# First version of a hand-synchronised two-phase layer: pre-norm causal attention with rotary embedding, then a top-2 mixture of experts with a shared expert

A Trainium2 kernel in raw Bass, reviewed for correctness before it was run.

## The reference

~~~python
import numpy as np
import jax
import jax.numpy as jnp
def _softmax(x, axis=-1):
    return jax.nn.softmax(x, axis=axis)
def _gelu(x):
    return jax.nn.gelu(x, approximate=True)
def _silu(x):
    return jax.nn.silu(x)
def _sigmoid(x):
    return jax.nn.sigmoid(x)
def _layernorm(x, axis=-1, eps=1e-05):
    m = jnp.mean(x, axis=axis, keepdims=True)
    v = jnp.var(x, axis=axis, keepdims=True)
    return (x - m) / jnp.sqrt(v + eps)
def _scatter_add(tgt, idx, src, axis=0):
    return tgt.at[idx].add(src)
def _segment_sum(src, seg, n):
    return jax.ops.segment_sum(src, seg, n)
kernel_name = 'mk_seq_preln_d1_jaxref_r8_c5e590'
def setup_inputs(seed: int=0):
    np.random.seed(seed)
    _w = jnp.asarray
    def _L0_attn_setup():
        import jax, jax.numpy as jnp
        import numpy as np
        MIN_TIMESCALE = 1.0
        MAX_TIMESCALE = 10000.0
        def llama_rope(x):
            B, S, N, H = x.shape
            half = H // 2
            fraction = 2.0 * jnp.arange(0, half, dtype=jnp.float32) / H
            timescale = MIN_TIMESCALE * (MAX_TIMESCALE / MIN_TIMESCALE) ** fraction
            position = jnp.arange(S, dtype=jnp.float32)[None, :, None, None]
            sinusoid = position / timescale[None, None, None, :]
            sin, cos = (jnp.sin(sinusoid), jnp.cos(sinusoid))
            xr = x.astype(jnp.float32).reshape(B, S, N, half, 2)
            x1, x2 = (xr[..., 0], xr[..., 1])
            r1 = x1 * cos - x2 * sin
            r2 = x2 * cos + x1 * sin
            out = jnp.stack((r1, r2), axis=-1).reshape(B, S, N, H)
            return out.astype(x.dtype)
        key = jax.random.key(seed)
        kx, kq, kk, kv, ko = jax.random.split(key, 5)
        B, S, D, N, H = (4, 256, 256, 16, 128)
        x = jax.random.normal(kx, (B, S, D), dtype=jnp.float32)
        wq = jax.random.normal(kq, (D, N, H), dtype=jnp.float32) / np.sqrt(D)
        wk = jax.random.normal(kk, (D, N, H), dtype=jnp.float32) / np.sqrt(D)
        wv = jax.random.normal(kv, (D, N, H), dtype=jnp.float32) / np.sqrt(D)
        wo = jax.random.normal(ko, (N, H, D), dtype=jnp.float32) / np.sqrt(N * H)
        return {'x': x, 'wq': wq, 'wk': wk, 'wv': wv, 'wo': wo}
    _L0_attn_in = _L0_attn_setup()
    def _L0_ffn_setup():
        import jax, jax.numpy as jnp
        import numpy as np
        B, S, H = (2, 256, 256)
        E, I, K = (8, 176, 2)
        SHARED_I = 176 * 2
        def _moe_forward(hidden_states, gate_w, w1, w3, w2, sw1, sw3, sw2):
            x = hidden_states.reshape(-1, H)
            T = x.shape[0]
            logits = x @ gate_w.T
            scores = jax.nn.softmax(logits, axis=-1)
            topk_w, topk_idx = jax.lax.top_k(scores, K)
            topk_w = topk_w / jnp.sum(topk_w, axis=-1, keepdims=True)
            h = jnp.einsum('th,ehi->eti', x, w1)
            g = jnp.einsum('th,ehi->eti', x, w3)
            y_all = jnp.einsum('eti,eih->eth', jax.nn.silu(h) * g, w2)
            tok = jnp.arange(T)[:, None]
            y_sel = y_all[topk_idx, tok]
            y = jnp.sum(y_sel * topk_w[..., None], axis=1)
            shared = jax.nn.silu(x @ sw1) * (x @ sw3) @ sw2
            return (y + shared).reshape(hidden_states.shape)
        key = jax.random.key(seed)
        ks = jax.random.split(key, 8)
        s = 0.02
        return {'hidden_states': jax.random.normal(ks[0], (B, S, H), jnp.float32), 'gate_w': jax.random.normal(ks[1], (E, H), jnp.float32) * s, 'w1': jax.random.normal(ks[2], (E, H, I), jnp.float32) * s, 'w3': jax.random.normal(ks[3], (E, H, I), jnp.float32) * s, 'w2': jax.random.normal(ks[4], (E, I, H), jnp.float32) * s, 'sw1': jax.random.normal(ks[5], (H, SHARED_I), jnp.float32) * s, 'sw3': jax.random.normal(ks[6], (H, SHARED_I), jnp.float32) * s, 'sw2': jax.random.normal(ks[7], (SHARED_I, H), jnp.float32) * s}
    _L0_ffn_in = _L0_ffn_setup()
    _d = {'L0_attn_x': _L0_attn_in['x'], 'L0_attn_wq': _L0_attn_in['wq'], 'L0_attn_wk': _L0_attn_in['wk'], 'L0_attn_wv': _L0_attn_in['wv'], 'L0_attn_wo': _L0_attn_in['wo'], 'L0_ffn_gate_w': _L0_ffn_in['gate_w'], 'L0_ffn_w1': _L0_ffn_in['w1'], 'L0_ffn_w3': _L0_ffn_in['w3'], 'L0_ffn_w2': _L0_ffn_in['w2'], 'L0_ffn_sw1': _L0_ffn_in['sw1'], 'L0_ffn_sw3': _L0_ffn_in['sw3'], 'L0_ffn_sw2': _L0_ffn_in['sw2']}
    _x0 = _d['L0_attn_x']
    _d['L0_attn_x'] = jax.random.normal(jax.random.fold_in(jax.random.key(seed), 1), (8, 256, 256), dtype=_x0.dtype)
    del _x0
    return _d
def reference(L0_attn_x, L0_attn_wq, L0_attn_wk, L0_attn_wv, L0_attn_wo, L0_ffn_gate_w, L0_ffn_w1, L0_ffn_w3, L0_ffn_w2, L0_ffn_sw1, L0_ffn_sw3, L0_ffn_sw2):
    def _L0_attn_ref(x, wq, wk, wv, wo):
        import jax, jax.numpy as jnp
        import numpy as np
        MIN_TIMESCALE = 1.0
        MAX_TIMESCALE = 10000.0
        def llama_rope(x):
            B, S, N, H = x.shape
            half = H // 2
            fraction = 2.0 * jnp.arange(0, half, dtype=jnp.float32) / H
            timescale = MIN_TIMESCALE * (MAX_TIMESCALE / MIN_TIMESCALE) ** fraction
            position = jnp.arange(S, dtype=jnp.float32)[None, :, None, None]
            sinusoid = position / timescale[None, None, None, :]
            sin, cos = (jnp.sin(sinusoid), jnp.cos(sinusoid))
            xr = x.astype(jnp.float32).reshape(B, S, N, half, 2)
            x1, x2 = (xr[..., 0], xr[..., 1])
            r1 = x1 * cos - x2 * sin
            r2 = x2 * cos + x1 * sin
            out = jnp.stack((r1, r2), axis=-1).reshape(B, S, N, H)
            return out.astype(x.dtype)
        q = jnp.einsum('bsd,dnh->bsnh', x, wq)
        k = jnp.einsum('bsd,dnh->bsnh', x, wk)
        v = jnp.einsum('bsd,dnh->bsnh', x, wv)
        q = llama_rope(q)
        k = llama_rope(k)
        head_dim = q.shape[-1]
        q = q / jnp.sqrt(jnp.asarray(head_dim, q.dtype))
        S = q.shape[1]
        logits = jnp.einsum('bqnh,bknh->bnqk', q, k)
        causal = jnp.tril(jnp.ones((S, S), dtype=bool))
        logits = jnp.where(causal[None, None, :, :], logits, jnp.asarray(-1e+30, logits.dtype))
        probs = jax.nn.softmax(logits.astype(jnp.float32), axis=-1).astype(v.dtype)
        attn = jnp.einsum('bnqk,bknh->bqnh', probs, v)
        return jnp.einsum('bqnh,nhd->bqd', attn, wo)
    def _L0_ffn_ref(hidden_states, gate_w, w1, w3, w2, sw1, sw3, sw2):
        import jax, jax.numpy as jnp
        import numpy as np
        B, S, H = (2, 256, 256)
        E, I, K = (8, 176, 2)
        SHARED_I = 176 * 2
        def _moe_forward(hidden_states, gate_w, w1, w3, w2, sw1, sw3, sw2):
            x = hidden_states.reshape(-1, H)
            T = x.shape[0]
            logits = x @ gate_w.T
            scores = jax.nn.softmax(logits, axis=-1)
            topk_w, topk_idx = jax.lax.top_k(scores, K)
            topk_w = topk_w / jnp.sum(topk_w, axis=-1, keepdims=True)
            h = jnp.einsum('th,ehi->eti', x, w1)
            g = jnp.einsum('th,ehi->eti', x, w3)
            y_all = jnp.einsum('eti,eih->eth', jax.nn.silu(h) * g, w2)
            tok = jnp.arange(T)[:, None]
            y_sel = y_all[topk_idx, tok]
            y = jnp.sum(y_sel * topk_w[..., None], axis=1)
            shared = jax.nn.silu(x @ sw1) * (x @ sw3) @ sw2
            return (y + shared).reshape(hidden_states.shape)
        return _moe_forward(hidden_states, gate_w, w1, w3, w2, sw1, sw3, sw2)
    x = L0_attn_x
    x = x + _L0_attn_ref(_layernorm(x, axis=-1), L0_attn_wq, L0_attn_wk, L0_attn_wv, L0_attn_wo)
    x = x + _L0_ffn_ref(_layernorm(x, axis=-1), L0_ffn_gate_w, L0_ffn_w1, L0_ffn_w3, L0_ffn_w2, L0_ffn_sw1, L0_ffn_sw3, L0_ffn_sw2)
    return x
_drawn_inputs = setup_inputs
def setup_inputs(seed=0):
    import zlib
    import numpy as np
    out = dict(_drawn_inputs(seed))
    spreads = {}
    factors = {'L0_ffn_gate_w': 6.691,
     'L0_ffn_w1': 5.867,
     'L0_ffn_w3': 5.818,
     'L0_ffn_w2': 5.807,
     'L0_ffn_sw1': 2.949,
     'L0_ffn_sw3': 2.915,
     'L0_ffn_sw2': 2.91}
    for name, (base, spread) in spreads.items():
        noise = np.random.default_rng([zlib.crc32(name.encode()), seed]).standard_normal(out[name].shape)
        drawn = base * np.exp(spread * noise) if base else spread * noise
        out[name] = jnp.asarray(drawn.astype(out[name].dtype))
    for name, factor in factors.items():
        out[name] = (out[name] * factor).astype(out[name].dtype)
    return out
~~~

## The kernel

A first version; none has passed the check yet.

The kernel keeps the residual stream in SBUF and runs attention over 8 batches of 16 heads, then the expert layer over 16 token tiles. Both phases are software pipelines across five engines, ordered only by explicit semaphores. Every float32 product is split into high and low float32r parts and summed as three matmuls, to keep near-float32 accuracy at float32r speed. Routing uses ranks of the logits and a tanh form of the two-way softmax, and the routing weights are folded into the activations before one long down projection.

~~~python
from contextlib import ExitStack
import numpy as np
import concourse.bass as bass
from concourse import mybir
F32 = mybir.dt.float32
F32R = mybir.dt.float32r
ALU = mybir.AluOpType
ACT = mybir.ActivationFunctionType
AX = mybir.AxisListType
P = 128
B, S, D = 8, 256, 256
N, H = 16, 128
DC = D // P
ST = S // P
G, GH = 4, 4
GW = GH * H
NT = B * ST
E, I = 8, 176
SI = 2 * I
UW = 2 * I
AW = SI + E * I
NB = -(-AW // P)
TAIL = AW - (NB - 1) * P
EPS = 1e-5
MASKED = -1e30
SCALE = float(H) ** -0.5
BIG = 3.0e38
NSTAGE = 4
CH = 1024
def attention_phase(nc, x, wq, wk, wv, wo, cos_t, sin_t, mask_t, ident_t, resid):
    ctx = ExitStack()
    with ctx:
        def sb(name, shape, dt=F32):
            return ctx.enter_context(nc.sbuf_tensor(name, shape, dt))
        def ps(name, shape):
            return ctx.enter_context(nc.psum_tensor(name, shape, F32))
        def sem(name):
            return ctx.enter_context(nc.semaphore(name))
        wqk = [[sb(f"w{a}_{b}", [P, G, DC, GH, H], F32R) for b in ("hi", "lo")] for a in "qk"]
        wvs = [sb(f"wv_{b}", [P, G, DC, GW], F32R) for b in ("hi", "lo")]
        wos = [sb(f"wo_{b}", [P, N, D], F32R) for b in ("hi", "lo")]
        cosn = sb("cosn", [P, S])
        sinn = sb("sinn", [P, S])
        mask = sb("mask", [P, S])
        ident = sb("ident", [P, P])
        xn = sb("xn", [P, ST, D])
        xnt = [sb(f"xnt_{b}", [P, DC, S], F32R) for b in ("hi", "lo")]
        work = sb("work", [P, NSTAGE * CH])
        rope_cos = work[:, 0:2 * 512].rearrange("p (a c s) -> p a c s", a=2, c=2)
        rope_sin = work[:, 1024:2048].rearrange("p (a c s) -> p a c s", a=2, c=2)
        roped = work[:, 2048:3072].rearrange("p (a c s) -> p a c s", a=2, c=2)
        negs = [work[:, 3072 + 384 * a:3456 + 384 * a] for a in range(2)]
        prob = [sb(f"prob{a}", [P, 3 * P]) for a in range(2)]
        qkt = [[sb(f"qkt_{b}{a}", [P, 2, S], F32R) for b in ("hi", "lo")] for a in range(2)]
        vs = [[sb(f"v_{b}{a}", [P, ST, GW], F32R) for b in ("hi", "lo")] for a in range(2)]
        pts = [sb(f"pt_{b}", [P, 4, P], F32R) for b in ("hi", "lo")]
        att = [[sb(f"att_{b}{a}", [P, S], F32R) for b in ("hi", "lo")] for a in range(2)]
        stats = sb("stats", [P, ST, 6])
        mv = sb("mv", [P, ST, 2])
        vare = sb("vare", [P, ST])
        rstd = sb("rstd", [P, ST])
        mhalf = sb("mhalf", [P, ST])
        bias = sb("bias", [P, 2, ST])
        rsum = sb("rsum", [P, 2, ST])
        rinv = sb("rinv", [P, 2, ST])
        p_qk = [ps(f"p_qk{a}", [P, 2, S]) for a in range(2)]
        p_v = ps("p_v", [P, GW])
        p_s = [ps(f"p_s{a}", [P, ST, S]) for a in range(2)]
        p_t = ps("p_t", [P, 4, P])
        p_o = ps("p_o", [P, 2, S])
        p_y = ps("p_y", [P, ST, D])
        x_in = sem("x_in")
        tables_in = sem("tables_in")
        staged = [sem(f"staged{a}") for a in range(NSTAGE)]
        w_hi = sem("w_hi")
        w_lo = sem("w_lo")
        consts = sem("consts")
        stats_done = sem("stats_done")
        mv_done = sem("mv_done")
        vare_done = sem("vare_done")
        rstd_done = sem("rstd_done")
        xn_done = sem("xn_done")
        xnt_ps = sem("xnt_ps")
        xnt_hi = sem("xnt_hi")
        xnt_lo = sem("xnt_lo")
        resid_done = sem("resid_done")
        v_ps = sem("v_ps")
        v_hi = sem("v_hi")
        v_lo = sem("v_lo")
        qk_ps = sem("qk_ps")
        rope_mul = sem("rope_mul")
        rope_add = sem("rope_add")
        qkt_hi = sem("qkt_hi")
        qkt_lo = sem("qkt_lo")
        s_ps = sem("s_ps")
        max0 = sem("max0")
        max1 = sem("max1")
        exp0 = sem("exp0")
        exp1 = sem("exp1")
        inv_done = sem("inv_done")
        prob_done = sem("prob_done")
        pt_ps = sem("pt_ps")
        pt_hi = sem("pt_hi")
        pt_lo = sem("pt_lo")
        o_ps = sem("o_ps")
        o_hi = sem("o_hi")
        o_lo = sem("o_lo")
        y_ps = sem("y_ps")
        pieces = []
        for g in range(G):
            for m, w in enumerate((wq, wk)):
                src = w.rearrange("(c p) n h -> p c (n h)", p=P)[:, :, g * GW:(g + 1) * GW]
                pieces.append((src, wqk[m][0][:, g], wqk[m][1][:, g], True))
            src = wv.rearrange("(c p) n h -> p c (n h)", p=P)[:, :, g * GW:(g + 1) * GW]
            pieces.append((src, wvs[0][:, g], wvs[1][:, g], False))
        for g in range(G):
            src = wo.rearrange("n h d -> h n d")[:, g * GH:(g + 1) * GH, :]
            pieces.append((src, wos[0][:, g * GH:(g + 1) * GH], wos[1][:, g * GH:(g + 1) * GH], False))
        def piece_views(n):
            _, hi, lo, permuted = pieces[n]
            raw = work[:, (n % NSTAGE) * CH:(n % NSTAGE + 1) * CH]
            if permuted:
                view = "p c n (two j) -> p (c n) two j"
                return (raw.rearrange("p (m j two) -> p m two j", two=2, j=H // 2),
                        hi.rearrange(view, two=2), lo.rearrange(view, two=2))
            flat = "p a b -> p (a b)"
            return raw, hi.rearrange(flat), lo.rearrange(flat)
        block = ctx.enter_context(nc.Block())
        @block.sync
        def _(sp):
            x_t = x.rearrange("b (t p) d -> p (b t) d", p=P)
            sp.dma_start(resid[:, 0:ST, :], x_t[:, 0:ST, :]).then_inc(x_in, 16)
            for dst, src in ((ident, ident_t), (cosn, cos_t), (sinn, sin_t), (mask, mask_t)):
                sp.dma_start(dst[:, :], src).then_inc(tables_in, 16)
            for n, (src, _, _, _) in enumerate(pieces):
                if n >= NSTAGE:
                    sp.wait_ge(w_lo, n - NSTAGE + 1)
                dst = work[:, (n % NSTAGE) * CH:(n % NSTAGE + 1) * CH]
                a = src.shape[1]
                sp.dma_start(dst.rearrange("p (a b) -> p a b", a=a), src).then_inc(staged[n % NSTAGE], 16)
                if n == 6:
                    sp.dma_start(resid[:, ST:NT, :], x_t[:, ST:NT, :]).then_inc(x_in, 16)
        @block.tensor
        def _(pe):
            def three(out, lhs, rhs, start, stop, more=False):
                for n, (a, b) in enumerate(((1, 0), (0, 1), (0, 0))):
                    mm = pe.matmul(out, lhs[a], rhs[b], start=start and n == 0, stop=stop and n == 2,
                                   skip_group_check=more)
                return mm
            def transpose_xn(c0):
                pe.wait_ge(xn_done, c0 + 1)
                for c in range(DC):
                    for t in range(ST):
                        mm = pe.transpose(p_v[:, c * S + t * P:c * S + (t + 1) * P],
                                          xn[:, t, c * P:(c + 1) * P], ident[:, :])
                mm.then_inc(xnt_ps, 1)
            def project(j, h):
                g, n = h // GH, h % GH
                for m in range(2):
                    for c in range(DC):
                        w = [wqk[m][b][:, g, c, n] for b in range(2)]
                        mm = three(p_qk[h % 2][:, m, :], w, [xnt[b][:, c] for b in range(2)],
                                   c == 0, c == DC - 1)
                mm.then_inc(qk_ps, 1)
            def values(g, t):
                for c in range(DC):
                    mm = three(p_v[:, :], [xnt[b][:, c, t * P:(t + 1) * P] for b in range(2)],
                               [wvs[b][:, g, c] for b in range(2)], c == 0, c == DC - 1)
                mm.then_inc(v_ps, 1)
            def scores(h):
                a = h % 2
                for t in range(ST):
                    mm = three(p_s[a][:, t, :], [qkt[a][b][:, 0, t * P:(t + 1) * P] for b in range(2)],
                               [qkt[a][b][:, 1, :] for b in range(2)], True, True)
                mm.then_inc(s_ps, 1)
            def transpose_probs(h):
                a = h % 2
                for slot, src in ((2, 0), (3, P), (1, 2 * P)):
                    mm = pe.transpose(p_t[:, slot, :], prob[a][:, src:src + P], ident[:, :])
                mm.then_inc(pt_ps, 1)
            def attend(h):
                g, n = h // GH, h % GH
                for k in range(ST):
                    v = [vs[g % 2][b][:, k, n * H:(n + 1) * H] for b in range(2)]
                    pt = [pts[b][:, 2 * (1 - k):2 * (1 - k) + 2, :] for b in range(2)]
                    mm = three(p_o[:, h % 2, :], v, pt, k == 0, k == ST - 1)
                mm.then_inc(o_ps, 1)
            def output(h):
                a = h % 2
                for t in range(ST):
                    mm = three(p_y[:, t, :], [att[a][b][:, t * P:(t + 1) * P] for b in range(2)],
                               [wos[b][:, h, :] for b in range(2)], h == 0 and t == 0,
                               h == N - 1 and t == ST - 1, more=True)
                mm.then_inc(y_ps, 1)
            pe.wait_ge(tables_in, 64)
            transpose_xn(0)
            pe.wait_ge(w_lo, 3)
            pe.wait_ge(xnt_lo, 1)
            for h in range(3):
                if h == 2:
                    pe.wait_ge(rope_mul, 1)
                project(h, h)
                if h < 2:
                    if h:
                        pe.wait_ge(v_lo, h)
                    values(0, h)
            pe.wait_ge(qkt_lo, 1)
            scores(0)
            pe.wait_ge(w_lo, len(pieces))
            pe.wait_ge(consts, 2)
            with pe.Fori(0, B) as b:
                j0 = b * N
                for h in range(N):
                    pe.wait_ge(prob_done, j0 + h + 1)
                    transpose_probs(h)
                    pe.wait_ge(qkt_lo, j0 + h + 2)
                    scores((h + 1) % N)
                    last = h == N - 1
                    if h == 12:
                        pe.wait_ge(v_lo, b * 8 + 8)
                        transpose_xn(b + 1)
                    if h == 13:
                        pe.wait_ge(xnt_lo, b + 2)
                    project(None, (h + 3) % N)
                    if h % 2 == 1 and not last:
                        unit = 2 + h // 2
                        pe.wait_ge(v_lo, b * 8 + unit)
                        values((h // GH + 1) % G, (h // 2) % 2)
                    pe.wait_ge(pt_lo, j0 + h + 1)
                    if h % GH == 0:
                        pe.wait_ge(v_lo, b * 8 + 2 * (h // GH) + 2)
                    attend(h)
                    if last:
                        pe.wait_ge(v_lo, b * 8 + 9)
                        values(0, 1)
                    if h >= 1:
                        pe.wait_ge(o_lo, j0 + h)
                        if h == 1:
                            pe.wait_ge(resid_done, b + 1)
                        output(h - 1)
                    if last:
                        pe.wait_ge(o_lo, j0 + N)
                        output(h)
        @block.vector
        def _(dve):
            def norm_stats(first):
                for t in range(ST):
                    src = resid[:, first + t, :]
                    op = nc.vector.bn_stats(stats[:, t, :], src)
                op.then_inc(stats_done, 1)
            def norm_mv(c0):
                dve.wait_ge(stats_done, c0 + 1)
                dve.nop(nofuse=True)
                for t in range(ST):
                    op = nc.vector.bn_aggr(mv[:, t, :], stats[:, t, :])
                op.then_inc(mv_done, 1)
            def norm_x(c0, first):
                dve.wait_ge(rstd_done, c0 + 1)
                for t in range(ST):
                    op = nc.vector.tensor_scalar(xn[:, t, :], resid[:, first + t, :], mv[:, t, 0:1],
                                                 rstd[:, t:t + 1], ALU.subtract, ALU.mult)
                op.then_inc(xn_done, 1)
            def rope_cosines(h):
                a = h % 2
                c = cosn[:, None, :].to_broadcast([P, 2, S])
                nc.vector.tensor_tensor(rope_cos[:, a], p_qk[a][:, :, :], c, ALU.mult)
            def rope_sines(h):
                a = h % 2
                for lo, hi in ((0, 64), (64, 0)):
                    sn = sinn[lo:lo + 64, None, :].to_broadcast([64, 2, S])
                    op = nc.vector.tensor_tensor(rope_sin[lo:lo + 64, a], p_qk[a][hi:hi + 64, :, :], sn,
                                                 ALU.mult)
                op.then_inc(rope_mul, 1)
            def mask_and_max(h, t):
                a = h % 2
                if t == 0:
                    nc.vector.tensor_tensor_reduce(negs[a][:, 0:P], p_s[a][:, 0, 0:P], mask[:, P:2 * P], -SCALE, BIG,
                                                   ALU.add, ALU.min, bias[:, a, 0:1]).then_inc(max0, 1)
                else:
                    nc.vector.tensor_tensor_reduce(negs[a][:, P:3 * P], p_s[a][:, 1, :], mask[:, :], -SCALE, BIG,
                                                   ALU.add, ALU.min, bias[:, a, 1:2]).then_inc(max1, 1)
            def invert(h):
                nc.vector.reciprocal(rinv[:, h % 2, :], rsum[:, h % 2, :]).then_inc(inv_done, 1)
            def value_lo(u):
                a = (u // 2) % 2
                nc.vector.tensor_tensor(vs[a][1][:, u % 2, :], p_v[:, :], vs[a][0][:, u % 2, :],
                                        ALU.subtract).then_inc(v_lo, 1)
            def probs_lo():
                nc.vector.tensor_tensor(pts[1][:, 1:4, :], p_t[:, 1:4, :], pts[0][:, 1:4, :],
                                        ALU.subtract).then_inc(pt_lo, 1)
            def att_lo(h):
                a = h % 2
                nc.vector.tensor_tensor(att[a][1][:, :], p_o[:, a, :], att[a][0][:, :],
                                        ALU.subtract).then_inc(o_lo, 1)
            def xnt_low():
                nc.vector.tensor_tensor(xnt[1][:, :, :], p_v[:, :].rearrange("p (c s) -> p c s", c=DC),
                                        xnt[0][:, :, :], ALU.subtract).then_inc(xnt_lo, 1)
            nc.vector.memset(mhalf[:, :], -0.5).then_inc(resid_done, 1)
            nc.vector.memset(pts[0][:, 0, :].bitcast(F32), 0.0)
            nc.vector.memset(pts[1][:, 0, :].bitcast(F32), 0.0).then_inc(consts, 2)
            dve.wait_ge(x_in, 16)
            norm_stats(0)
            norm_mv(0)
            norm_x(0, 0)
            dve.wait_ge(xnt_hi, 1)
            xnt_low()
            for n in range(len(pieces)):
                raw, hi, lo = piece_views(n)
                dve.wait_ge(w_hi, n + 1)
                nc.vector.tensor_tensor(lo, raw, hi, ALU.subtract).then_inc(w_lo, 1)
            dve.wait_ge(w_lo, len(pieces))
            for h in range(3):
                dve.wait_ge(qk_ps, h + 1)
                if h == 2:
                    dve.wait_ge(rope_add, 1)
                rope_cosines(h)
                rope_sines(h)
                if h < 2:
                    dve.wait_ge(v_hi, h + 1)
                    value_lo(h)
            dve.wait_ge(s_ps, 1)
            mask_and_max(0, 0)
            mask_and_max(0, 1)
            dve.wait_ge(exp1, 1)
            invert(0)
            dve.wait_ge(x_in, 32)
            with dve.Fori(0, B) as b:
                j0 = b * N
                nxt = ((b + 1) % B) * ST
                for h in range(N):
                    last = h == N - 1
                    dve.wait_ge(pt_hi, j0 + h + 1)
                    probs_lo()
                    dve.wait_ge(s_ps, j0 + h + 2)
                    dve.nop(nofuse=True)
                    mask_and_max((h + 1) % N, 0)
                    mask_and_max((h + 1) % N, 1)
                    if h == 12:
                        dve.wait_ge(xnt_hi, b + 2)
                        xnt_low()
                    dve.wait_ge(qk_ps, j0 + h + 4)
                    dve.wait_ge(rope_add, j0 + h + 2)
                    rope_cosines((h + 3) % N)
                    dve.wait_ge(exp1, j0 + h + 2)
                    invert((h + 1) % N)
                    rope_sines((h + 3) % N)
                    if h % 2 == 1 and not last:
                        unit = (2 + h // 2) % 8
                        dve.wait_ge(v_hi, b * 8 + 3 + h // 2)
                        value_lo(unit)
                    dve.wait_ge(o_hi, j0 + h + 1)
                    att_lo(h)
                    if last:
                        dve.wait_ge(v_hi, b * 8 + 10)
                        value_lo(1)
                    if h == 6:
                        norm_stats(nxt)
                    if h == 7:
                        norm_mv(b + 1)
                    if h == 9:
                        norm_x(b + 1, nxt)
                dve.wait_ge(y_ps, j0 + N)
                nc.vector.tensor_tensor(resid[:, bass.ds(b * ST, ST), :], resid[:, bass.ds(b * ST, ST), :],
                                        p_y[:, :, :], ALU.add).then_inc(resid_done, 1)
        @block.scalar
        def _(act):
            def values_hi(u):
                a = (u // 2) % 2
                nc.scalar.copy(vs[a][0][:, u % 2, :], p_v[:, :]).then_inc(v_hi, 1)
            def qkt_high(h):
                a = h % 2
                nc.scalar.copy(qkt[a][0][:, :, :], roped[:, a]).then_inc(qkt_hi, 1)
            def exps(h, t):
                a = h % 2
                c = slice(0, P) if t == 0 else slice(P, 3 * P)
                nc.scalar.activation(prob[a][:, c], negs[a][:, c], ACT.Exp, bias=bias[:, a, t:t + 1], scale=-1.0,
                                     accum_out=rsum[:, a, t:t + 1]).then_inc((exp0, exp1)[t], 1)
            def normalise(h):
                a = h % 2
                nc.scalar.activation(prob[a][:, 0:P], prob[a][:, 0:P], ACT.Copy, scale=rinv[:, a, 0:1])
                nc.scalar.activation(prob[a][:, P:3 * P], prob[a][:, P:3 * P], ACT.Copy,
                                     scale=rinv[:, a, 1:2]).then_inc(prob_done, 1)
            def xnt_high():
                nc.scalar.copy(xnt[0][:, :, :], p_v[:, :].rearrange("p (c s) -> p c s", c=DC)).then_inc(xnt_hi, 1)
            act.wait_ge(xnt_ps, 1)
            xnt_high()
            for n in range(len(pieces)):
                raw, hi, lo = piece_views(n)
                act.wait_ge(staged[n % NSTAGE], 16 * (n // NSTAGE + 1))
                nc.scalar.copy(hi, raw).then_inc(w_hi, 1)
            for h in range(2):
                act.wait_ge(v_ps, h + 1)
                values_hi(h)
                act.wait_ge(rope_add, h + 1)
                qkt_high(h)
            for t in range(ST):
                act.wait_ge((max0, max1)[t], 1)
                exps(0, t)
            act.wait_ge(inv_done, 1)
            normalise(0)
            with act.Fori(0, B) as b:
                j0 = b * N
                for h in range(N):
                    last = h == N - 1
                    act.wait_ge(pt_ps, j0 + h + 1)
                    nc.scalar.copy(pts[0][:, 1:4, :], p_t[:, 1:4, :]).then_inc(pt_hi, 1)
                    for t in range(ST):
                        act.wait_ge((max0, max1)[t], j0 + h + 2)
                        exps((h + 1) % N, t)
                    if h == 12:
                        act.wait_ge(xnt_ps, b + 2)
                        act.wait_ge(qk_ps, j0 + N)
                        xnt_high()
                    act.wait_ge(rope_add, j0 + h + 3)
                    qkt_high((h + 2) % N)
                    act.wait_ge(inv_done, j0 + h + 2)
                    normalise((h + 1) % N)
                    if h % 2 == 1 and not last:
                        act.wait_ge(v_ps, b * 8 + 3 + h // 2)
                        values_hi((2 + h // 2) % 8)
                    act.wait_ge(o_ps, j0 + h + 1)
                    nc.scalar.copy(att[h % 2][0][:, :], p_o[:, h % 2, :]).then_inc(o_hi, 1)
                    if last:
                        act.wait_ge(v_ps, b * 8 + 10)
                        values_hi(1)
        @block.gpsimd
        def _(pool):
            def rsqrt(c0):
                pool.wait_ge(mv_done, c0 + 1)
                pool.nop(nofuse=True)
                nc.gpsimd.tensor_scalar(vare[:, :], mv[:, :, 1], EPS, 1.0, ALU.add, ALU.mult).then_inc(vare_done, 1)
                pool.wait_ge(vare_done, c0 + 1)
                nc.gpsimd.tensor_tensor(rstd[:, :], vare[:, :], mhalf[:, :], ALU.pow).then_inc(rstd_done, 1)
            def add(h):
                a = h % 2
                nc.gpsimd.tensor_tensor(roped[:, a], rope_cos[:, a], rope_sin[:, a], ALU.add).then_inc(rope_add, 1)
            def low(h):
                a = h % 2
                nc.gpsimd.tensor_tensor(qkt[a][1][:, :, :], roped[:, a], qkt[a][0][:, :, :],
                                        ALU.subtract).then_inc(qkt_lo, 1)
            rsqrt(0)
            for h in range(2):
                pool.wait_ge(rope_mul, h + 1)
                add(h)
                pool.wait_ge(qkt_hi, h + 1)
                low(h)
            with pool.Fori(0, B) as b:
                j0 = b * N
                for h in range(N):
                    pool.wait_ge(rope_mul, j0 + h + 3)
                    pool.wait_ge(qkt_lo, j0 + h + 1)
                    add((h + 2) % N)
                    pool.wait_ge(qkt_hi, j0 + h + 3)
                    low((h + 2) % N)
                    if h == 7:
                        rsqrt(b + 1)
def experts_phase(nc, gate_w, w1, w3, w2, sw1, sw3, sw2, ident_t, before_t, resid, out):
    ctx = ExitStack()
    with ctx:
        def sb(name, shape, dt=F32):
            return ctx.enter_context(nc.sbuf_tensor(name, shape, dt))
        def ps(name, shape):
            return ctx.enter_context(nc.psum_tensor(name, shape, F32))
        def sem(name):
            return ctx.enter_context(nc.semaphore(name))
        NU = E + 2
        UP = UW + E
        NR = E + 1
        ups = [sb(f"up_{b}", [P, NU, DC, UP], F32R) for b in ("hi", "lo")]
        downs = [sb(f"down_{b}", [P, NB, D], F32R) for b in ("hi", "lo")]
        stage = sb("stage", [P, NU, DC, UP])
        stage_d = sb("stage_d", [P, NB, D])
        ident = sb("ident2", [P, P])
        before = sb("before", [P, E, E])
        xn = sb("xn2", [P, D])
        xnt = [sb(f"xn2t_{b}", [P, DC, P], F32R) for b in ("hi", "lo")]
        silu = sb("silu", [P, 3, SI])
        acts = sb("acts", [P, NB * P])
        actt = [[sb(f"actt_{b}{a}", [P, 4, P], F32R) for b in ("hi", "lo")] for a in range(2)]
        stats = sb("stats2", [P, 6])
        mv = sb("mv2", [P, 2])
        vare = sb("vare2", [P, 1])
        rstd = sb("rstd2", [P, 1])
        mhalf = sb("mhalf2", [P, 1])
        logit = sb("logit", [P, E])
        top = sb("top", [P, 8])
        gap = sb("gap", [P, 1])
        th = sb("th", [P, 1])
        wtop = sb("wtop", [P, 2])
        above = sb("above", [P, E, E])
        equal = sb("equal", [P, E, E])
        rank = sb("rank", [P, E])
        wfirst = sb("wfirst", [P, E])
        wt = sb("wt", [P, E])
        p_u = [ps(f"p_u{a}", [P, 512]) for a in range(4)]
        p_x = ps("p_x", [P, DC, P])
        p_a = [ps(f"p_a{a}", [P, 4, P]) for a in range(2)]
        p_y = ps("p_y2", [P, D])
        consts_in = sem("consts_in")
        staged = [sem(f"staged_up{u}") for u in range(NU)]
        staged_d = sem("staged_d")
        w_hi = sem("w_hi2")
        w_lo = sem("w_lo2")
        stats_done = sem("stats2_done")
        mv_done = sem("mv2_done")
        vare_done = sem("vare2_done")
        rstd_done = sem("rstd2_done")
        xn_done = sem("xn2_done")
        xnt_ps = sem("xn2t_ps")
        xnt_hi = sem("xn2t_hi")
        xnt_lo = sem("xn2t_lo")
        gap_done = sem("gap_done")
        th_done = sem("th_done")
        router = sem("router")
        y_ps = sem("y2_ps")
        res_done = sem("res_done")
        stored = sem("stored")
        u_ps = sem("u_ps")
        silu_done = sem("silu_done")
        act_done = sem("act_done")
        a_ps = sem("a_ps")
        a_hi = sem("a_hi")
        a_lo = sem("a_lo")
        groups = [list(range(g, min(g + 4, NB))) for g in range(0, NB, 4)]
        NG = len(groups)
        rows = [P] * (NB - 1) + [TAIL]
        ready = [2 + max(0, -(-(min(g[-1] * P + P, AW) - SI - I) // I)) for g in groups]
        RS = 8
        def read_by(u):
            return (1, 2, 2)[u] if u < 3 else u
        def spans(g):
            n = len(groups[g])
            return [(0, n, P)] if g < NG - 1 or TAIL == P else [(0, n - 1, P), (n - 1, n, TAIL)]
        block = ctx.enter_context(nc.Block())
        @block.sync
        def _(sp):
            def up_src(w):
                return w.rearrange("(c p) i -> p c i", p=P)
            sp.dma_start(ident[:, :], ident_t).then_inc(consts_in, 16)
            sp.dma_start(before[:, :, :], before_t).then_inc(consts_in, 16)
            for u in range(NU):
                if u in (1, 2):
                    sp.dma_start(stage[:, u, :, 0:UW], up_src((sw1, sw3)[u - 1])).then_inc(staged[u], 32)
                else:
                    e = max(0, u - 2)
                    sp.dma_start(stage[:, u, :, 0:I], up_src(w1[e])).then_inc(staged[u], 16)
                    sp.dma_start(stage[:, u, :, I:UW], up_src(w3[e])).then_inc(staged[u], 16)
                if u == 0:
                    with nc.allow_non_contiguous_dma(reason="the router's 2048 weights, transposed"):
                        for c in range(DC):
                            sp.dma_start(stage[:, 0, c, UW:UP],
                                         gate_w[:, c * P:(c + 1) * P].rearrange("e p -> p e"))\
                              .then_inc(staged[0], 16)
            down_parts = 0
            for src, first, count in [(sw2, 0, SI)] + [(w2[e], SI + e * I, I) for e in range(E)]:
                done = 0
                while done < count:
                    blk, p0 = (first + done) // P, (first + done) % P
                    n = min(P - p0, count - done)
                    sp.dma_start(stage_d[p0:p0 + n, blk, :], src[done:done + n, :]).then_inc(staged_d, 16)
                    done += n
                    down_parts += 1
            assert down_parts == DOWN_PARTS
            out_t = out.rearrange("b (s p) d -> p (b s) d", p=P)
            with sp.Fori(0, NT) as t:
                sp.wait_ge(res_done, t + 2)
                sp.dma_start(out_t[:, bass.ds(t, 1), :], resid[:, bass.ds(t, 1), :]).then_inc(stored, 16)
            sp.wait_ge(stored, 16 * NT)
        @block.tensor
        def _(pe):
            def transpose_xn(tile):
                pe.wait_ge(xn_done, tile + 1)
                for c in range(DC):
                    mm = pe.transpose(p_x[:, c, :], xn[:, c * P:(c + 1) * P], ident[:, :])
                mm.then_inc(xnt_ps, 1)
            def up(u):
                w = UP if u == 0 else UW
                for c in range(DC):
                    for n, (a, b) in enumerate(((1, 0), (0, 1), (0, 0))):
                        mm = pe.matmul(p_u[u % 4][:, 0:w], xnt[a][:, c, :], ups[b][:, u, c, 0:w],
                                       start=c == 0 and n == 0, stop=c == DC - 1 and n == 2)
                mm.then_inc(u_ps, 1)
            def transpose_acts(t, g):
                pe.wait_ge(act_done, t * NR + ready[g])
                for k, blk in enumerate(groups[g]):
                    r = rows[blk]
                    mm = pe.transpose(p_a[g % 2][0:r, k, :], acts[:, blk * P:blk * P + r], ident[:, :])
                mm.then_inc(a_ps, 1)
            def down(t, g):
                pe.wait_ge(a_lo, t * NG + g + 1)
                for k, blk in enumerate(groups[g]):
                    r = rows[blk]
                    for n, (a, b) in enumerate(((1, 0), (0, 1), (0, 0))):
                        mm = pe.matmul(p_y[:, :], actt[g % 2][a][0:r, k, :], downs[b][0:r, blk, :],
                                       start=blk == 0 and n == 0, stop=blk == NB - 1 and n == 2)
                if g == NG - 1:
                    mm.then_inc(y_ps, 1)
            pe.wait_ge(consts_in, 32)
            transpose_xn(0)
            pe.wait_ge(xnt_lo, 1)
            for u in range(3):
                pe.wait_ge(w_lo, u + 1)
                up(u)
            pe.wait_ge(w_lo, NU + 1)
            with pe.Fori(0, NT) as t:
                for u in range(3, NU):
                    if u >= 4:
                        pe.wait_ge(act_done, t * NR + read_by(u - 4))
                    up(u)
                    if u == 4:
                        transpose_acts(t, 0)
                    if u == 5:
                        pe.wait_ge(res_done, t + 1)
                        down(t, 0)
                    if u == 7:
                        transpose_acts(t, 1)
                    if u == 8:
                        transpose_xn(t + 1)
                transpose_acts(t, 2)
                down(t, 1)
                pe.wait_ge(xnt_lo, t + 2)
                pe.wait_ge(act_done, t * NR + read_by(8))
                up(0)
                transpose_acts(t, 3)
                up(1)
                down(t, 2)
                up(2)
                down(t, 3)
        @block.vector
        def _(dve):
            def norm_stats(tile):
                nc.vector.bn_stats(stats[:, :], resid[:, bass.ds(tile, 1), :]).then_inc(stats_done, 1)
            def norm_mv(count):
                dve.wait_ge(stats_done, count)
                dve.nop(nofuse=True)
                nc.vector.bn_aggr(mv[:, :], stats[:, :]).then_inc(mv_done, 1)
            def norm_x(count, tile):
                dve.wait_ge(rstd_done, count)
                nc.vector.tensor_scalar(xn[:, :].rearrange("p (o d) -> p o d", o=1), resid[:, bass.ds(tile, 1), :], mv[:, 0:1],
                                        rstd[:, 0:1], ALU.subtract, ALU.mult).then_inc(xn_done, 1)
            def xnt_low(count):
                dve.wait_ge(xnt_hi, count)
                nc.vector.tensor_tensor(xnt[1][:, :, :], p_x[:, :, :], xnt[0][:, :, :],
                                        ALU.subtract).then_inc(xnt_lo, 1)
            def route(tile):
                base = tile * RS
                def step(k, op):
                    op.then_inc(router, 1)
                    dve.wait_ge(router, base + k)
                    if k == 1:
                        dve.nop(nofuse=True)
                dve.wait_ge(silu_done, tile * NR + 1)
                step(1, nc.vector.tensor_copy(logit[:, :], p_u[0][:, UW:UP]))
                step(2, nc.vector.max(top[:, :], logit[:, :]))
                nc.vector.tensor_tensor(gap[:, :], top[:, 0:1], top[:, 1:2], ALU.subtract).then_inc(gap_done, 1)
                other = logit[:, None, :].to_broadcast([P, E, E])
                own = logit[:, :, None].to_broadcast([P, E, E])
                nc.vector.tensor_tensor(above[:, :, :], other, own, ALU.is_gt)
                step(3, nc.vector.tensor_tensor(equal[:, :, :], other, own, ALU.is_equal))
                step(4, nc.vector.tensor_tensor(equal[:, :, :], equal[:, :, :], before[:, :, :], ALU.mult))
                step(5, nc.vector.tensor_tensor(above[:, :, :], above[:, :, :], equal[:, :, :], ALU.add))
                nc.vector.tensor_reduce(rank[:, :], above[:, :, :], AX.X, ALU.add)
                dve.wait_ge(th_done, tile + 1)
                nc.vector.tensor_scalar(wtop[:, 0:1], th[:, :], 0.5, 0.5, ALU.mult, ALU.add)
                step(6, nc.vector.tensor_scalar(wtop[:, 1:2], th[:, :], -0.5, 0.5, ALU.mult, ALU.add))
                nc.vector.tensor_scalar(wfirst[:, :], rank[:, :], 0.0, wtop[:, 0:1], ALU.is_equal, ALU.mult)
                step(7, nc.vector.tensor_scalar(wt[:, :], rank[:, :], 1.0, wtop[:, 1:2], ALU.is_equal, ALU.mult))
                step(8, nc.vector.tensor_tensor(wt[:, :], wt[:, :], wfirst[:, :], ALU.add))
            def expert_act(base, e):
                r = 1 if e == 0 else e + 2
                bank = p_u[0 if e == 0 else (e + 2) % 4]
                dve.wait_ge(silu_done, base + r)
                c = SI + e * I
                nc.vector.scalar_tensor_tensor(acts[:, c:c + I], silu[:, e % 2, 0:I], wt[:, e:e + 1], bank[:, I:UW],
                                               ALU.mult, ALU.mult).then_inc(act_done, 1)
            def shared_act(base, ubase):
                dve.wait_ge(silu_done, base + 2)
                dve.wait_ge(u_ps, ubase + 3)
                nc.vector.tensor_tensor(acts[:, 0:SI], silu[:, 2, :], p_u[2][:, 0:UW], ALU.mult).then_inc(act_done, 1)
            def acts_low(t, g):
                dve.wait_ge(a_hi, t * NG + g + 1)
                for lo, hi, r in spans(g):
                    op = nc.vector.tensor_tensor(actt[g % 2][1][0:r, lo:hi, :], p_a[g % 2][0:r, lo:hi, :],
                                                 actt[g % 2][0][0:r, lo:hi, :], ALU.subtract)
                op.then_inc(a_lo, 1)
            nc.vector.memset(mhalf[:, :], -0.5).then_inc(res_done, 1)
            norm_stats(0)
            norm_mv(1)
            norm_x(1, 0)
            xnt_low(1)
            for u in range(NU):
                w = UP if u == 0 else UW
                dve.wait_ge(w_hi, u + 1)
                nc.vector.tensor_tensor(ups[1][:, u, :, 0:w], stage[:, u, :, 0:w], ups[0][:, u, :, 0:w],
                                        ALU.subtract).then_inc(w_lo, 1)
            dve.wait_ge(w_hi, NU + 1)
            for lo, hi, r in ((0, NB - 1, P), (NB - 1, NB, TAIL)):
                op = nc.vector.tensor_tensor(downs[1][0:r, lo:hi, :], stage_d[0:r, lo:hi, :], downs[0][0:r, lo:hi, :],
                                             ALU.subtract)
            op.then_inc(w_lo, 1)
            dve.wait_ge(consts_in, 32)
            route(0)
            expert_act(0, 0)
            shared_act(0, 0)
            with dve.Fori(0, NT) as t:
                nxt = (t + 1) % NT
                for e in range(1, E):
                    expert_act(t * NR, e)
                    if e == 1:
                        norm_stats(nxt)
                    if e == 2:
                        norm_mv(t + 2)
                        acts_low(t, 0)
                    if e == 4:
                        norm_x(t + 2, nxt)
                    if e == 5:
                        acts_low(t, 1)
                xnt_low(t + 2)
                acts_low(t, 2)
                route(t + 1)
                expert_act(t * NR + NR, 0)
                acts_low(t, 3)
                shared_act(t * NR + NR, t * NU + NU)
                dve.wait_ge(y_ps, t + 1)
                tile = resid[:, bass.ds(t, 1), :]
                nc.vector.tensor_tensor(tile, tile, p_y[:, :].rearrange("p (o d) -> p o d", o=1),
                                        ALU.add).then_inc(res_done, 1)
        @block.scalar
        def _(act):
            def gate(base, ubase, e):
                u = 0 if e == 0 else e + 2
                act.wait_ge(u_ps, ubase + u + 1)
                nc.scalar.activation(silu[:, e % 2, 0:I], p_u[u % 4][:, 0:I], ACT.Silu).then_inc(silu_done, 1)
            def shared_gate(ubase):
                act.wait_ge(u_ps, ubase + 2)
                nc.scalar.activation(silu[:, 2, :], p_u[1][:, 0:UW], ACT.Silu).then_inc(silu_done, 1)
            def tanh(tile):
                act.wait_ge(gap_done, tile + 1)
                nc.scalar.activation(th[:, :], gap[:, :], ACT.Tanh, scale=0.5).then_inc(th_done, 1)
            def acts_high(t, g):
                act.wait_ge(a_ps, t * NG + g + 1)
                for lo, hi, r in spans(g):
                    op = nc.scalar.copy(actt[g % 2][0][0:r, lo:hi, :], p_a[g % 2][0:r, lo:hi, :])
                op.then_inc(a_hi, 1)
            def xnt_high(count):
                act.wait_ge(xnt_ps, count)
                nc.scalar.copy(xnt[0][:, :, :], p_x[:, :, :]).then_inc(xnt_hi, 1)
            xnt_high(1)
            for u in range(NU):
                w = UP if u == 0 else UW
                act.wait_ge(staged[u], 64 if u == 0 else 32)
                nc.scalar.copy(ups[0][:, u, :, 0:w], stage[:, u, :, 0:w]).then_inc(w_hi, 1)
            act.wait_ge(staged_d, 16 * DOWN_PARTS)
            for lo, hi, r in ((0, NB - 1, P), (NB - 1, NB, TAIL)):
                op = nc.scalar.copy(downs[0][0:r, lo:hi, :], stage_d[0:r, lo:hi, :])
            op.then_inc(w_hi, 1)
            gate(0, 0, 0)
            tanh(0)
            shared_gate(0)
            with act.Fori(0, NT) as t:
                for e in range(1, E):
                    if e >= 2:
                        act.wait_ge(act_done, t * NR + (1 if e == 2 else e))
                    gate(t * NR, t * NU, e)
                    if e == 2:
                        acts_high(t, 0)
                    if e == 5:
                        acts_high(t, 1)
                xnt_high(t + 2)
                acts_high(t, 2)
                act.wait_ge(act_done, t * NR + 8)
                gate(t * NR + NR, t * NU + NU, 0)
                tanh(t + 1)
                acts_high(t, 3)
                shared_gate(t * NU + NU)
        @block.gpsimd
        def _(pool):
            def rsqrt(count):
                pool.wait_ge(mv_done, count)
                pool.nop(nofuse=True)
                nc.gpsimd.tensor_scalar(vare[:, :], mv[:, 1:2], EPS, 1.0, ALU.add, ALU.mult).then_inc(vare_done, 1)
                pool.wait_ge(vare_done, count)
                nc.gpsimd.tensor_tensor(rstd[:, :], vare[:, :], mhalf[:, :], ALU.pow).then_inc(rstd_done, 1)
            rsqrt(1)
            with pool.Fori(0, NT) as t:
                rsqrt(t + 2)
DOWN_PARTS = sum((first + count - 1) // P - first // P + 1
                 for first, count in [(0, SI)] + [(SI + e * I, I) for e in range(E)])
def build(nc, x, wq, wk, wv, wo, gate_w, w1, w3, w2, sw1, sw3, sw2, cos_t, sin_t, mask_t, ident_t,
          before_t, out):
    with nc.sbuf_tensor("resid", [P, NT, D], F32) as resid:
        attention_phase(nc, x, wq, wk, wv, wo, cos_t, sin_t, mask_t, ident_t, resid)
        experts_phase(nc, gate_w, w1, w3, w2, sw1, sw3, sw2, ident_t, before_t, resid, out)
def shape_constants():
    fraction = (np.float32(2.0) * np.arange(H // 2, dtype=np.float32)) / np.float32(H)
    timescale = np.power(np.float32(10000.0), fraction, dtype=np.float32)
    angle = np.arange(S, dtype=np.float32)[None, :] / timescale[:, None]
    cos, sin = np.cos(angle).astype(np.float32), np.sin(angle).astype(np.float32)
    row, col = np.arange(P)[:, None], np.arange(P)[None, :]
    diagonal = np.where(col <= row, 0.0, MASKED)
    return {
        "cos_t": np.concatenate([cos, cos]),
        "sin_t": np.concatenate([-sin, sin]),
        "mask_t": np.concatenate([np.zeros((P, P)), diagonal], axis=1).astype(np.float32),
        "ident_t": np.eye(P, dtype=np.float32),
        "before_t": np.broadcast_to(np.tril(np.ones((E, E), np.float32), -1), (P, E, E)).copy(),
    }
_INS = ["L0_attn_x", "L0_attn_wq", "L0_attn_wk", "L0_attn_wv", "L0_attn_wo", "L0_ffn_gate_w", "L0_ffn_w1",
        "L0_ffn_w3", "L0_ffn_w2", "L0_ffn_sw1", "L0_ffn_sw3", "L0_ffn_sw2"]
def kernel(**inputs):
    import concourse.bacc as _bacc
    from concourse.bass_utils import run_bass_kernel_spmd as _run
    nc = _bacc.Bacc("TRN2", target_bir_lowering=False, num_devices=1)
    arrays, args = {}, []
    for name, a in [(n, inputs[n]) for n in _INS] + list(shape_constants().items()):
        a = np.ascontiguousarray(a)
        arrays[f"in_{name}"] = a
        args.append(nc.dram_tensor(f"in_{name}", a.shape, mybir.dt.from_np(a.dtype), kind="ExternalInput").ap())
    args.append(nc.dram_tensor("out_x", (B, S, D), F32, kind="ExternalOutput").ap())
    build(nc, *args)
    r = _run(nc, [arrays], core_ids=[0])
    return r.results[0]["out_x"]
~~~

## The check

The check is the build for the chip, then a run in the instruction-level simulator with its race detector on. The run must end, and the outputs must be finite and agree with the reference within bounds. The ways it can end:

A. it passes
B. a data race: two accesses to the same memory (SBUF, PSUM or DRAM) that nothing orders, a PSUM bank conflict among them
C. a semaphore race: a wait that different increments can meet, or an increment or clear that is not ordered with a wait and can change what the wait sees
D. deadlock or hang: instructions wait on each other for ever, whether the build finds the cycle, the simulator stops, or the run times out
E. NaN or inf turns up in an output or on the way
F. wrong values: finite, but they differ from the reference by more than the check allows
G. a read of memory that was never written or still holds another tile's data, or an access out of bounds
H. the build refuses the kernel: no space, an operand or instruction that the hardware rules do not allow, or a check of the builder such as low-precision accumulation
I. the chip stops the program with an error

## The review, before the run

**Space.** Attention uses about 204.8 KiB per partition: 128 of weights, 16 `resid`, 16 `work`, 16 `vs`, 8 `qkt`, and the rest. About 208 KiB is usable, so it fits narrowly. Its eight PSUM tensors are each a full 2 KiB. The expert phase also has eight, but `p_x` and `p_y2` are 1 KiB, so separation relies on bank-granular allocation.

**Staging.** Piece n waits for `w_lo >= n-3`, so each `work` slot is free and each `staged` semaphore has one DMA in flight. The second `x_in` DMA follows `w_lo >= 3`, which DVE reaches only after its wait for 16. `tables_in`, `consts_in` and `staged[0]` are waited on at their full totals.

**Attention, with J = 16b + h.**
- `p_qk`: `project(h+3)` follows `qkt_lo >= J+2`. That implies the rope of head h+1 has left the bank.
- `p_s`: `scores(h+1)` follows `prob_done >= J+1`, which is later than the max over head h-1.
- `p_t`, `pts`: ACT copies, then DVE subtracts after `pt_hi`. PE rewrites `p_t` only after `pt_lo` was waited on for `attend(h-1)`.
- `p_o`: both halves share a bank. `attend(h)` waits for `pt_lo >= J+1`, and DVE issues that `probs_lo` after `att_lo(h-1)`, so no reader remains.
- `p_v`: `v_lo` is 2 in the prologue plus 8 per batch. At h=12 it is 8b+8, exactly the wait. At h=15 the waits 8b+9 and `v_ps` 8b+10 also match.
- `xnt`: ACT waits for `qk_ps >= j0+N` before overwriting it, so `project(15)` has read the old copy. PE waits for `xnt_lo >= b+2` at h=13.
- `prob`, `rsum`, `rinv`, `negs`, `roped` and `att` have two copies each. Each reuse follows a wait covering the reader two heads back.
- `p_y`: one `start` at h=0, t=0 clears the bank's bits, so t=1 overwrites first and then accumulates. The PSUM page of the Trainium skill describes this idiom for disjoint columns. `resid_done >= b+1` protects the next batch.

**Expert phase.** The `act_done` order per tile is expert 0, shared, experts 1 to 7.
- `read_by` matches this order for u=4 to 9.
- `up(1)` needs count 9, and `transpose_acts(t, 3)` supplies it because `ready` is [2, 5, 8, 9].
- `silu[1]` for the next expert 1 is protected through `gap_done`, which DVE raises after expert 7.
- `p_a` and `actt` reuse follow the earlier `down` and `a_lo`.
- AW=1760 gives 14 blocks with a tail of 96. Every access to the last block stops at row 96, so unwritten rows are not read.

**Same-engine reads.** `bn_aggr`, `vare` and the router steps wait on their own semaphores. `normalise` rereads `prob` after `inv_done`, which follows `exp1`. `rank` is covered by router step 6.

**Deadlock.** At h=12, ACT needs `project(15)`, which needs `xn_done` from DVE at h=9. That needs Pool's `rsqrt` at h=7 and DVE's `norm_mv` at h=7. No cycle appears. The expert loop closes in the same way. Extra work after the last trip reads batch or tile 0 and is never used.

**Values.**
- The even/odd permutation of `wq` and `wk` agrees with the halves in `rope_sines`, and the signs in `sin_t` are right.
- Score scaling, the diagonal mask and the exp of `-negs + min` give the softmax.
- `pts` slot 0 is zeroed for future keys.
- Routing weights are sigmoid(gap) and its complement, and ties go to the lower index as in top-k.
- The three-product split leaves little chance of flipping a top-2 choice.

**Least trusted place.** The operand forms the builder must accept:
- the float32 `bitcast` memset of float32r `pts`;
- register-valued `resid[:, first + t, :]`;
- `bn_stats` on `resid[:, bass.ds(tile, 1), :]` into a two-dimensional `stats`;
- a single DMA with `then_inc(staged[u], 32)`. The skill's DMA page says an increment that is a larger multiple of 16 is handled, which answers this one.

The hand-over between phases also relies on the block's closing barrier and on semaphores starting again from zero.

A 56%, B 9%, C 5%, D 5%, E 3%, F 5%, G 3%, H 12%, I 2%.

Forecast: A

## The result

The version passed the check.

## Why

The run passed with the race detector on. The orderings below are counted from the code. Every broken variant mentioned is not run.

**`xnt` in attention.** At h=12 PE calls `transpose_xn(b + 1)` and only then `project(None, (h + 3) % N)` for head 15, which still needs the old batch. `xnt_ps` therefore fires too early to permit the overwrite. ACT's extra line `act.wait_ge(qk_ps, j0 + N)` closes this: there are 3 projections in the prologue and 13 by h=12, so 16b+16 means head 15 has read its operands. The last old-batch `values` is at h=11, earlier on PE. Without that wait, ACT would race `project(15)`.

**`p_v`.** It serves both `values` and `transpose_xn`. `v_lo` is 2 after the prologue, plus one at each of h=1, 3, 5, 7, 9, 11, so `pe.wait_ge(v_lo, b * 8 + 8)` at h=12 covers every earlier reader. At h=13 `pe.wait_ge(xnt_lo, b + 2)` covers the readers of the transposes before `values` rewrites the bank. At h=12 a count one smaller would let PE write while DVE may still read.

**`work`.** Staged weights share bytes with `rope_cos`, `rope_sin`, `roped` and `negs`. DVE's `dve.wait_ge(w_lo, len(pieces))` comes before its first rope. Pool writes `roped` only after `rope_mul`, and the maxima come later still.

**`p_o` and `p_y`.** Two heads share the `p_o` bank. `attend(h)` waits for `pt_lo >= j0+h+1`, and DVE issues that subtraction after `att_lo(h-1)`, so the bank is idle. `p_y` keeps two accumulation groups open with a single start, `h == 0 and t == 0`. Starting at both t of head 0 would clear the bits of the other half and lose the first of the two halves' head-0 sum.

**`p_u` and `xnt` in the expert phase.** `act_done` counts expert 0, shared, then experts 1 to 7, nine per tile. `read_by` maps u=0, 1, 2 to 1, 2, 2 and every later u to itself, which is that order. `transpose_xn(t + 1)` comes after `up(8)` but before `up(9)`. ACT has already waited in `gate(t * NR, t * NU, e)` at e=7 for `u_ps` 10t+10, which is 3 from the prologue plus 7, so `up(9)` is complete before `xnt_high`.

**Same-engine reads.** `normalise` rereads `prob` only after `inv_done`, which follows DVE's wait on `exp1`. In `route`, `rank` has no increment of its own. It completes before the `step(6, ...)` instruction, and that wait precedes its readers.

**Tail rows.** The last block has 96 rows. `spans`, `rows` and the tail loops keep every access inside them, so the block's unwritten rows are not read.

**Values.** `pts` slot 0 is zeroed for future keys, and exp uses the row minimum of the negated scores. The outputs, computed with the three-product split, agreed with the reference within the bounds.

**Not settled.** One pass does not show which waits are necessary or how much error margin remains. The barrier and the semaphore starting values between the two blocks are inferred from the pass, not from a printed line.

## On a chip

A chip run is not shown. The ScalarE page of the Trainium skill says activation tables are generated to per-function error budgets, such as 400 ULP for exp. Nothing shown settles how float32r splitting behaves on silicon.

## The review in hindsight

The forecast was right. The deciding step was counting semaphores with prologue values included, as in "At h=12 it is 8b+8, exactly the wait", and pairing it with "ACT waits for `qk_ps >= j0+N` before overwriting it".

At least two reuses were left unclosed. The review checked the staging slots of `work` but not that the rope buffers and `negs` lie on the same bytes; `dve.wait_ge(w_lo, len(pieces))` closes that. It also did not treat `xnt` in the expert phase, where `up(9)` is issued after `transpose_xn(t + 1)`. The e=7 gate's wait on `u_ps` closes that.

The 12% on a build refusal fits the operand forms the review trusted least, such as the float32 `bitcast` memset and the dynamically sliced `bn_stats`. The review named them without a line that settles them. The run shows that the build accepted them.

## What to carry to other kernels

In a hand-synchronised pipeline, write down each semaphore's prologue count and per-trip count before judging a wait. Where a producer is issued ahead of the last reader of the old data, look for a second wait that covers that reader, as `qk_ps` does here for `xnt`. Check buffers that alias staging memory separately from the staging loop itself. For accumulation groups open at once in the same PSUM bank and the same partition quadrants, check that no matmul after the first one issued there carries a start, and that the groups use disjoint columns.
